# A change to a kernel

A Trainium2 kernel in Tile for eight cores. Each change is traced through the code before it is run; then its result is given, and at the end why.

## The inputs

From the reference program:

~~~python
kernel_name = 'mk_flamingo_gated_d1_seqx_r4_aeed24'
~~~

The reference program's inputs, by name, type and shape, before any split over the cores:

~~~text
x: bfloat16 [16, 256, 256]
ctx_1024: bfloat16 [16, 256, 256]
g_xattn: bfloat16 [1]
g_ffn: bfloat16 [1]
L0_xattn_w_q: bfloat16 [256, 256]
L0_xattn_b_q: bfloat16 [256]
L0_xattn_w_k: bfloat16 [256, 256]
L0_xattn_b_k: bfloat16 [256]
L0_xattn_w_v: bfloat16 [256, 256]
L0_xattn_b_v: bfloat16 [256]
L0_xattn_w_o: bfloat16 [256, 256]
L0_xattn_b_o: bfloat16 [256]
L0_ffn_conf_w: bfloat16 [8, 256]
L0_ffn_conf_b: bfloat16 [8]
L0_ffn_gate_w: bfloat16 [8, 1024, 256]
L0_ffn_up_w: bfloat16 [8, 1024, 256]
L0_ffn_down_w: bfloat16 [8, 256, 1024]
L0_ffn_wealth: bfloat16 [8]
~~~

## The kernel

This version passes the check below. Parts that the changes do not touch are left out, as marked.

~~~python
import concourse.bass as bass
import concourse.tile as tile
from concourse import dve_ops, mybir
from concourse.libnrt import PhysicalAddress
from concourse.replica_groups import get_dma_mask_from_physical, logical_to_physical_core_id
BF = mybir.dt.bfloat16
F16 = mybir.dt.float16
F32 = mybir.dt.float32
I32 = mybir.dt.int32
U32 = mybir.dt.uint32
ALU = mybir.AluOpType
ACTF = mybir.ActivationFunctionType
AX = mybir.AxisListType
PSUM = bass.MemoryType.PSUM
ENGS = [mybir.EngineType.PE, mybir.EngineType.Activation, mybir.EngineType.DVE]
GROUPS = [list(range(8))]
ALL8 = ("core_a", "core_b", "hbm")
def input_shard_spec():
    return {
        "x": (ALL8, None, None),
        "ctx_1024": (ALL8, None, None),
        "L0_ffn_gate_w": (None, ALL8, None),
        "L0_ffn_up_w": (None, ALL8, None),
        "L0_ffn_down_w": (None, None, ALL8),
    }
def kernel(tc, ins, outs):
    nc = tc.nc
    from contextlib import ExitStack
    with ExitStack() as es:
        sb = es.enter_context(tc.tile_pool(name="sb", bufs=1))
        es.enter_context(tc.manual_schedule(engines=set(ENGS) | {mybir.EngineType.Pool}))
        yes = [sb.tile([128, 2, 512], BF, name=f"ye{i}") for i in range(3)]
        identf = sb.tile([128, 128], F32, name="identf")
        ident = sb.tile([128, 128], BF, name="ident")
# ... lines 35 to 38 left out
        p1 = es1.enter_context(tc.tile_pool(name="p1", bufs=1))
        wk = es1.enter_context(tc.tile_pool(name="wk", bufs=2))
        def row(ap):
            return ap.rearrange("(o n) -> o n", o=1)
        x_sb = sb.tile([128, 4, 256], BF, name="x_sb")
        ctx_sb = p1.tile([128, 4, 256], BF, name="ctx_sb")
        wnat = {n: p1.tile([128, 2, 256], BF, name=f"wnat_{n}") for n in "qkvo"}
        gate_sb = p1.tile([128, 8, 256], BF, name="gate_sb")
        up_sb = p1.tile([128, 8, 256], BF, name="up_sb")
        down_sb = p1.tile([128, 8, 2, 128], BF, name="down_sb")
        def load_w(eng, n):
            eng.dma_start(out=wnat[n][:], in_=ins[f"L0_xattn_w_{n}"][:].rearrange("(o p) d -> p o d", p=128))
# ... lines 51 to 54 left out
        misc = sb.tile([1, 32], BF, name="misc")
        nc.vector.memset(misc[:], 0.0)
        conf_sb = sb.tile([8, 256], BF, name="conf_sb")
        brow = {}
        for n in ("q", "k"):
            brow[n] = sb.tile([1, 16, 32], BF, name=f"brow_{n}")
# ... lines 61 to 64 left out
        table = sb.tile([1, 2], F32, name="table")
# ... lines 66 to 73 left out
        bocol = sb.tile([128, 2], BF, name="bocol")
        nc.sync.dma_start(out=bocol[:], in_=ins["L0_xattn_b_o"][:].rearrange("(c p) -> p c", p=128))
        brow["o"] = sb.tile([1, 1, 256], BF, name="brow_o")
        nc.sync.dma_start(out=brow["o"][:, 0, :], in_=row(ins["L0_xattn_b_o"][:]))
        ball = p1.tile([128, 1, 256], BF, name="ball")
# ... lines 79 to 83 left out
        ones = sb.tile([1, 128], BF, name="ones")
        nc.vector.memset(ones[:], 1.0)
        onesf = sb.tile([1, 128], F32, name="onesf")
        nc.vector.memset(onesf[:], 1.0)
        mhalf = sb.tile([128, 2], F32, name="mhalf")
        nc.vector.memset(mhalf[:], -0.5)
        wT = {}
        for n in ("q", "k"):
            wT[n] = p1.tile([128, 2, 16, 32], BF, name=f"wT_{n}")
            nc.vector.memset(wT[n][:], 0.0)
        va, mpad = [], []
        for b in range(2):
            mpad.append(p1.tile([128, 2, 16, 32], BF, name=f"mpad{b}"))
            nc.gpsimd.memset(mpad[b][:], 0.0)
        iota8 = sb.tile([128, 2, 2, 8], F32, name="iota8")
        pre = sb.tile([128, 2, 3, 16], F32, name="pre")
        slots = sb.tile([128, 512], F16, name="slots")
        onesb = sb.tile([128, 128], BF, name="onesb")
        tri = sb.tile([128, 128], BF, name="tri")
        for b in range(2):
            va.append(p1.tile([128, 2, 16, 17], BF, name=f"va{b}"))
        def late_constants():
            for b in range(2):
                nc.gpsimd.memset(va[b][:, :, :, 16:17], 1.0)
            nc.gpsimd.iota(iota8[:], pattern=[[0, 2], [0, 2], [1, 8]], base=0, channel_multiplier=0, allow_small_or_imprecise_dtypes=True)
            nc.gpsimd.memset(pre[:], 0.0)
            nc.gpsimd.iota(slots[:], pattern=[[1, 512]], base=1, channel_multiplier=0, allow_small_or_imprecise_dtypes=True)
            nc.gpsimd.memset(onesb[:], 1.0)
            nc.gpsimd.affine_select(out=tri[:], in_=onesb[:], compare_op=ALU.is_gt, fill=0.0, base=0, pattern=[[1, 128]], channel_multiplier=-1)
            for t_ in yes:
                nc.gpsimd.memset(t_[:], 0.0)
        parcels = [[0], [1], [2, 3], [4, 5], [6, 7]]
        all_p = [sb.tile([128, 8, 768 * len(g)], BF, name=f"all_w{g[0]}") for g in parcels]
        all_w = [all_p[i][:, :, 768 * j:768 * (j + 1)] for i, g in enumerate(parcels) for j in range(len(g))]
        with tc.tile_pool(name="ps1", bufs=1, space=PSUM) as ps:
            def pE(shape=(128, 512), dt=F32):
                return ps.tile(list(shape), dt, name="pE", tag="E", bufs=4)
            def pM():
                return ps.tile([128, 2, 256], F32, name="pM", tag="M", bufs=3)
            bank = ps.tile([128, 512], F32, name="bank", tag="P", bufs=1)
            def ln_stats(src):
                st = wk.tile([128, 2, 6], F32, name="ln_st", tag="ln_st")
                mv = wk.tile([128, 2, 2], F32, name="ln_mv", tag="ln_mv")
                rs = wk.tile([128, 2], F32, name="ln_rs", tag="ln_rs")
                for i in range(2):
                    nc.vector.bn_stats(out=st[:, i, :], in_=src[:, i, :])
                for i in range(2):
                    nc.vector.bn_aggr(out=mv[:, i, :], in_=st[:, i, :])
                nc.vector.tensor_scalar(rs[:], mv[:, :, 1], 1e-5, None, ALU.add)
                nc.gpsimd.tensor_tensor(out=rs[:], in0=rs[:], in1=mhalf[:], op=ALU.pow)
                return mv, rs
            def turn_tokens(dst, src, b):
                pt = pE((128, 2, 256), BF)
                for qt in range(2):
                    for ib in range(2):
                        nc.tensor.transpose(pt[:, ib, qt * 128:(qt + 1) * 128], src[:, 2 * b + qt, ib * 128:(ib + 1) * 128], ident[:])
                nc.scalar.copy(out=dst[:, :, b * 256:(b + 1) * 256], in_=pt[:])
            def turn_w(n, pt):
                for ib in range(2):
                    for ob in range(2):
                        nc.tensor.transpose(pt[:, ib, ob * 128:(ob + 1) * 128], wnat[n][:, ob, ib * 128:(ib + 1) * 128], ident[:])
                if n in ("q", "k"):
                    nc.vector.tensor_copy(out=wT[n][:, :, :, 0:16], in_=pt[:].rearrange("p i (h d) -> p i h d", d=16))
                else:
                    wT[n] = p1.tile([128, 2, 256], BF, name=f"wT_{n}")
                    nc.scalar.copy(out=wT[n][:], in_=pt[:])
            xn = p1.tile([128, 4, 256], BF, name="xn")
            xT = p1.tile([128, 2, 512], BF, name="xT")
            xnT = p1.tile([128, 2, 512], BF, name="xnT")
            ctxT = p1.tile([128, 2, 512], BF, name="ctxT")
            qp = p1.tile([128, 4, 512], BF, name="qp")
            kp = p1.tile([128, 4, 512], BF, name="kp")
            def heat(n, where=None):
                where = bank[:, 384:512] if where is None else where[:, 0, 0:128]
                for _ in range(n):
                    nc.tensor.matmul(where, lhsT=ident[:], rhs=ident[:], start=True, stop=True)
            stats = {0: ln_stats(x_sb[:, 0:2, :])}
            def norm(b, eng=nc.vector):
                mv, rs = stats[b]
                for i in range(2):
                    eng.tensor_scalar(xn[:, 2 * b + i, :], x_sb[:, 2 * b + i, :], mv[:, i, 0:1], rs[:, i:i + 1], ALU.subtract, ALU.mult)
# ... lines 165 to 174 left out
            bcol = sb.tile([128, 8], F32, name="bcol")
            nc.vector.tensor_scalar(bcol[:, 0:4], pcol[:, 0:4], 0.25, None, ALU.mult)
            nc.vector.tensor_copy(out=bcol[:, 4:8], in_=pcol[:, 4:8])
            def proj(n, g, b):
                pe = pE((128, 256))
                bt = slice(b * 256, (b + 1) * 256)
                src, dst, i = (xnT, qp, g) if n == "q" else (ctxT, kp, 4 + g)
                for ib in range(2):
                    nc.tensor.matmul(pe[:], lhsT=wT[n][:, ib, g * 4:(g + 1) * 4, :].rearrange("p h d -> p (h d)"), rhs=src[:, ib, bt], start=(ib == 0), stop=(ib == 1))
                nc.scalar.activation(out=dst[:, g, bt], in_=pe[:], func=ACTF.Identity, bias=bcol[:, i:i + 1], scale=0.25 if n == "q" else 1.0)
# ... lines 185 to 193 left out
            def both(g, b):
                return lambda: (proj("k", g, b), proj("q", g, b))
            def proj_v(b):
                pv = pE((128, 2, 256))
                for kt in range(2):
                    for ib in range(2):
                        nc.tensor.matmul(pv[:, kt, :], lhsT=ctxT[:, ib, b * 256 + kt * 128:b * 256 + (kt + 1) * 128], rhs=wT["v"][:, ib, :], start=(ib == 0), stop=(ib == 1))
                return lambda: nc.vector.tensor_tensor(out=va[b][:, :, :, 0:16], in0=pv[:].rearrange("p t (h d) -> p t h d", d=16),
                                        in1=ball[:].to_broadcast([128, 2, 256]).rearrange("p t (h d) -> p t h d", d=16), op=ALU.add)
            my_p = [(p1 if g[0] < 4 else sb).tile([128, 768 * len(g)], BF, name=f"my_w{g[0]}") for g in parcels]
            my_w = [my_p[i][:, 768 * j:768 * (j + 1)] for i, g in enumerate(parcels) for j in range(len(g))]
            def turn_expert(e, copy, late=False):
                pt = pE((128, 768), BF)
                for ib in range(2):
                    nc.tensor.transpose(pt[:, ib * 128:(ib + 1) * 128], gate_sb[:, e, ib * 128:(ib + 1) * 128], ident[:])
                for ib in range(2):
                    nc.tensor.transpose(pt[:, 256 + ib * 128:256 + (ib + 1) * 128], up_sb[:, e, ib * 128:(ib + 1) * 128], ident[:])
                for ib in range(2):
                    nc.tensor.transpose(pt[:, 512 + ib * 128:512 + (ib + 1) * 128], down_sb[:, e, ib, :], ident[:])
                evac = lambda: copy(out=my_w[e], in_=pt[:])
                return evac if late else evac()
            early = {}
            mpads, pms, qas, pxs, pas, atts = {}, {}, {}, {}, {}, {}
            def at(i):
                return i // 4, i % 4, slice((i // 4) * 256, (i // 4 + 1) * 256)
            def scores(i, jp):
                b, g, bq = at(i)
                for j in (2 * jp, 2 * jp + 1):
                    if (i, j) not in pms:
                        pms[i, j] = pM()
                for qt in range(2):
                    for j in (2 * jp, 2 * jp + 1):
                        r = slice(32 * j, 32 * j + 32)
                        nc.tensor.matmul(pms[i, j][:, qt, :], lhsT=qp[r, g, b * 256 + qt * 128:b * 256 + (qt + 1) * 128], rhs=kp[r, g, bq], start=True, stop=True)
            def rowmax(i, j):
                b, g, bq = at(i)
                nc.vector.tensor_reduce(out=mpad[b][:, :, g * 4 + j, 16:17].rearrange("p t o -> p (t o)"), in_=pms.pop((i, j))[:], axis=AX.X, op=ALU.max, negate=True)
            def turn_max(i):
                b, g, bq = at(i)
                mt = bank[:, 272:400].bitcast(BF)
                for qt in range(2):
                    nc.tensor.transpose(mt[:, qt * 128:(qt + 1) * 128], mpad[b][:, qt, g * 4:(g + 1) * 4, :].rearrange("p h d -> p (h d)"), ident[:])
                qas[i] = mt
            def shift_q(i):
                b, g, bq = at(i)
                mt = qas[i]
                qas[i] = wk.tile([128, 256], BF, name="qa", tag="qa")
                nc.vector.tensor_tensor(out=qas[i][:], in0=mt, in1=qp[:, g, bq], op=ALU.add)
            def exps(i, jp):
                b, g, bq = at(i)
                pes = {j: early.pop((i, j), None) or pE((128, 2, 256)) for j in (2 * jp, 2 * jp + 1)}
                for kb in range(2):
                    for j in pes:
                        r = slice(32 * j, 32 * j + 32)
                        nc.tensor.matmul(pes[j][:, kb, :], lhsT=kp[r, g, b * 256 + kb * 128:b * 256 + (kb + 1) * 128], rhs=qas[i][r, :], start=True, stop=True)
                for j in pes:
                    pxs[i, j] = wk.tile([128, 2, 256], BF, name="pexp", tag="pexp", bufs=8)
                    nc.scalar.activation(out=pxs[i, j][:], in_=pes[j][:], func=ACTF.Exp)
            def weighted(i):
                b, g, bq = at(i)
                if g % 2 == 0:
                    pas[i // 2] = bank[:, 0:272].rearrange("p (q a h d) -> p q a h d", a=2, q=2, h=4)
                pa = pas[i // 2]
                for j in range(4):
                    px = pxs.pop((i, j))
                    for qt in range(2):
                        for kb in range(2):
                            nc.tensor.matmul(pa[:, qt, g % 2, j, :], lhsT=px[:, kb, qt * 128:(qt + 1) * 128], rhs=va[b][:, kb, g * 4 + j, :], start=(kb == 0), stop=(kb == 1))
            rcs = {}
            def invert(i):
                rcs[i] = wk.tile([128, 2, 8, 1], F32, name="rc", tag="rc")
                nc.vector.reciprocal(out=rcs[i][:], in_=pas[i // 2].rearrange("p q a h d -> p q (a h) d")[:, :, :, 16:17])
            def normalise(i):
                b, g, bq = at(i)
                if g == 1:
                    atts[b] = p1.tile([128, 2, 256], BF, name=f"att{b}")
                nc.vector.tensor_tensor(
                    out=atts[b][:, :, (g - 1) * 64:(g + 1) * 64].rearrange("p q (h d) -> p q h d", d=16),
                    in0=pas[i // 2].rearrange("p q a h d -> p q (a h) d")[:, :, :, 0:16], in1=rcs[i][:].to_broadcast([128, 2, 8, 16]), op=ALU.mult)
            cst = {}
            def split3(src, n):
                parts = sb.tile([128, 3, 2, 8], BF, name=f"{n}_parts")
                rest = sb.tile([128, 2, 8], F32, name=f"{n}_rest")
                nc.gpsimd.tensor_copy(out=parts[:, 0], in_=src)
                nc.gpsimd.tensor_tensor(out=rest[:], in0=src, in1=parts[:, 0], op=ALU.subtract)
                nc.gpsimd.tensor_copy(out=parts[:, 1], in_=rest[:])
                nc.gpsimd.tensor_tensor(out=parts[:, 2], in0=rest[:], in1=parts[:, 1], op=ALU.subtract)
                return parts
            def prep0():
                miscf = sb.tile([1, 32], F32, name="miscf")
                nc.scalar.copy(out=miscf[:], in_=misc[:])
                conf_f = sb.tile([8, 256], F32, name="conf_f")
                nm = sb.tile([8, 1], F32, name="nm")
                nc.scalar.activation(out=conf_f[:], in_=conf_sb[:], func=ACTF.Copy, accum_out=nm[:])
                nc.gpsimd.tensor_scalar(nm[:], nm[:], 1.0 / 256.0, None, ALU.mult)
                nc.gpsimd.tensor_scalar(conf_f[:], conf_f[:], nm[:], None, ALU.subtract)
                cst.update(miscf=miscf, conf_f=conf_f)
            def prep12():
                both_p = pE((128, 48))
                nc.tensor.matmul(both_p[:, 0:32], lhsT=onesf[:], rhs=cst["miscf"][:], start=True, stop=True)
                for ib in range(2):
                    nc.tensor.transpose(both_p[:, 32 + ib * 8:40 + ib * 8], cst["conf_f"][:, ib * 128:(ib + 1) * 128], identf[0:8, 0:8])
                confT = sb.tile([128, 2, 8], F32, name="confT")
                nc.scalar.copy(out=confT[:], in_=both_p[:, 32:48].rearrange("p (i e) -> p i e", i=2))
                tg = sb.tile([128, 2], F32, name="tg")
                nc.scalar.activation(out=tg[:], in_=both_p[:, 0:2], func=ACTF.Tanh)
                cbw = sb.tile([128, 2, 8], F32, name="cbw")
                nc.scalar.copy(out=cbw[:, 0, :], in_=both_p[:, 8:16])
                nc.scalar.activation(out=cbw[:, 1, :], in_=both_p[:, 16:24], func=ACTF.Copy, scale=0.5)
                cst.update(tg=tg, cbw=cbw, confp=split3(confT[:], "conf"))
            def prep3x():
                pw = pE((128, 5, 8))
                for t in range(4):
                    for i, (ib, n) in enumerate((ib, n) for ib in range(2) for n in range(3)):
# ... lines 308 to 310 left out
                lx = sb.tile([128, 4, 8], F32, name="lx")
                nc.scalar.copy(out=lx[:], in_=pw[:, 0:4, :])
                lb = sb.tile([128, 1, 8], F32, name="lb")
                nc.scalar.activation(out=lb[:, 0, :], in_=pw[:, 4, :], func=ACTF.Copy, scale=cst["tg"][:, 0:1])
                nc.gpsimd.tensor_tensor(out=lx[:], in0=lx[:], in1=lb[:].to_broadcast([128, 4, 8]), op=ALU.add)
                cst.update(lx=lx)
            def prep3w():
                pw = pE((128, 2, 8))
                for db in range(2):
                    for i, (ob, n) in enumerate((ob, n) for ob in range(2) for n in range(3)):
                        nc.tensor.matmul(pw[:, db, :], lhsT=wnat["o"][:, ob, db * 128:(db + 1) * 128], rhs=cst["confp"][:, n, ob, :], start=(i == 0), stop=(i == 5))
                lw = sb.tile([128, 2, 8], F32, name="lw")
                nc.scalar.copy(out=lw[:], in_=pw[:])
                cst.update(wcp=split3(lw[:], "wc"))
            x1 = sb.tile([128, 4, 256], F32, name="x1")
            xb = sb.tile([128, 4, 256], BF, name="xb")
            w12 = sb.tile([128, 4, 2], F32, name="w12")
            oh = sb.tile([128, 4, 2, 8], BF, name="oh")
            sel = sb.tile([128, 4, 8], BF, name="sel")
            warm = sb.tile([128, 2], F32, name="warm")
            aTs, lns, tops, dws, pts = {}, {}, {}, {}, {}
            def out0(b, halves=(0, 1)):
                if halves[0] == 0:
                    pts[b] = pE((128, 2, 256), BF)
                    aTs[b] = wk.tile([128, 2, 256], BF, name="aT", tag="aT")
                for ib in halves:
                    for qt in range(2):
                        nc.tensor.transpose(pts[b][:, ib, qt * 128:(qt + 1) * 128], atts[b][:, qt, ib * 128:(ib + 1) * 128], ident[:])
                nc.scalar.copy(out=aTs[b][:, halves[0]:halves[-1] + 1], in_=pts[b][:, halves[0]:halves[-1] + 1])
            def out1(b):
                po = pM()
                nc.tensor.matmul(po[:], lhsT=ones[:], rhs=brow["o"][:].to_broadcast([1, 2, 256]), start=True, stop=False)
                def rest():
                    for ib in range(2):
                        for qt in range(2):
                            nc.tensor.matmul(po[:, qt, :], lhsT=aTs[b][:, ib, qt * 128:(qt + 1) * 128], rhs=wT["o"][:, ib, :], start=False, stop=(qt == 1 and ib == 1))
                        yield
                    for t in range(2):
                        nc.vector.scalar_tensor_tensor(out=x1[:, 2 * b + t, :], in0=po[:, t, :], scalar=cst["tg"][:, 0:1], in1=x_sb[:, 2 * b + t, :], op0=ALU.mult, op1=ALU.add)
                        yield
                    st = wk.tile([128, 2, 6], F32, name="ln_st", tag="ln_st")
                    mv = wk.tile([128, 2, 2], F32, name="ln_mv", tag="ln_mv")
                    rs = wk.tile([128, 2], F32, name="ln_rs", tag="ln_rs")
# ... lines 354 to 359 left out
                    yield
                    nc.vector.tensor_scalar(rs[:], mv[:, :, 1], 1e-5, None, ALU.add)
                    nc.gpsimd.tensor_tensor(out=rs[:], in0=rs[:], in1=mhalf[:], op=ALU.pow)
                return rest()
            def out2a(b):
                tg, cbw, lx = cst["tg"], cst["cbw"], cst["lx"]
                ts = slice(2 * b, 2 * b + 2)
                pl = ps.tile([128, 2, 8], F32, name="pl", tag="M", bufs=3)
                for i in range(2):
                    for m, (ib, n) in enumerate((ib, n) for ib in range(2) for n in range(3)):
                        nc.tensor.matmul(pl[:, i, :], lhsT=aTs[b][:, ib, i * 128:(i + 1) * 128], rhs=cst["wcp"][:, n, ib, :], start=(m == 0), stop=(m == 5))
                bids = wk.tile([128, 2, 8], F32, name="bids", tag="bids")
                tops[b] = bids
                def rest():
                    nc.vector.scalar_tensor_tensor(out=bids[:], in0=pl[:], scalar=tg[:, 0:1], in1=lx[:, ts, :], op0=ALU.mult, op1=ALU.add)
                    yield
                    mv, rs = lns[b]
                    for i in range(2):
                        nc.vector.scalar_tensor_tensor(out=bids[:, i, :], in0=bids[:, i, :], scalar=rs[:, i:i + 1], in1=cbw[:, 0, :], op0=ALU.mult, op1=ALU.add)
                    nc.scalar.activation(out=bids[:], in_=bids[:], func=ACTF.Tanh, scale=0.5)
                    if b == 0:
                        nb = wk.tile([128, 2], F32, name="nb", tag="nb")
                        nc.vector.scalar_tensor_tensor(out=nb[:], in0=mv[:, :, 0], scalar=-1.0, in1=rs[:], op0=ALU.mult, op1=ALU.mult)
                        for i in range(2):
                            nc.scalar.activation(out=xb[:, i, :], in_=x1[:, i, :], func=ACTF.Identity, bias=nb[:, i:i + 1], scale=rs[:, i:i + 1])
                return rest()
            def second_norm(b, eng, which):
                mv, rs = lns[b]
                for i in which:
                    eng.tensor_scalar(xb[:, 2 * b + i, :], x1[:, 2 * b + i, :], mv[:, i, 0:1], rs[:, i:i + 1], ALU.subtract, ALU.mult)
            def out3(b):
                tg, cbw = cst["tg"], cst["cbw"]
                bids = tops[b]
                ts = slice(2 * b, 2 * b + 2)
                nc.vector.scalar_tensor_tensor(out=bids[:], in0=bids[:], scalar=1.0, in1=cbw[:, 1:2, :].to_broadcast([128, 2, 8]), op0=ALU.add, op1=ALU.mult)
                yield
                top = wk.tile([128, 2, 8], F32, name="top", tag="top")
                idx = wk.tile([128, 2, 8], U32, name="idx", tag="idx")
                for i in range(2):
                    nc.vector.max(out=top[:, i, :], in_=bids[:, i, :])
                yield
                for i in range(2):
                    nc.vector.max_index(out=idx[:, i, :], in_max=top[:, i, :], in_values=bids[:, i, :])
                yield
                idxf = wk.tile([128, 2, 2, 1], F32, name="idxf", tag="idxf")
# ... lines 405 to 407 left out
                yield
                nc.vector.tensor_tensor(out=sel[:, ts, :], in0=oh[:, ts, 0, :], in1=oh[:, ts, 1, :], op=ALU.add)
                dw = dws[b] = sb.tile([128, 2, 1], F32, name=f"dw{b}")
                nc.vector.tensor_tensor(out=dw[:], in0=top[:, :, 1:2], in1=top[:, :, 0:1], op=ALU.subtract)
                nc.scalar.activation(out=dw[:], in_=dw[:], func=ACTF.Exp)
                if b == 1:
                    second_norm(b, nc.vector, (1,))
                    nc.scalar.activation(out=warm[:], in_=dw[:, :, 0], func=ACTF.Silu)
            def weights(b):
                ts = slice(2 * b, 2 * b + 2)
                dw = dws[b]
                one = wk.tile([128, 2, 1], F32, name="one", tag="one")
                nc.gpsimd.memset(one[:], -1.0)
                nc.gpsimd.tensor_scalar(w12[:, ts, 0:1], dw[:], 1.0, None, ALU.add)
                nc.gpsimd.tensor_tensor(out=w12[:, ts, 0:1], in0=w12[:, ts, 0:1], in1=one[:], op=ALU.pow)
                nc.gpsimd.tensor_tensor(out=w12[:, ts, 1:2], in0=dw[:], in1=w12[:, ts, 0:1], op=ALU.mult)
                nc.gpsimd.tensor_scalar(w12[:, ts, :], w12[:, ts, :], cst["tg"][:, 1:2], None, ALU.mult)
            rk = sb.tile([128, 4, 8], F32, name="rk")
            pos = sb.tile([128, 4, 2], F32, name="pos")
            ns = sb.tile([128, 4, 8], I32, name="ns")
            cnt = sb.tile([128, 2, 8], F32, name="cnt")
            rk7 = sb.tile([128, 2], F32, name="rk7")
            ns7 = sb.tile([128, 2], I32, name="ns7")
            base = sb.tile([128, 2, 1, 8], F32, name="base")
            def rank(b):
                ts = slice(2 * b, 2 * b + 2)
                pn = pE((128, 2, 8))
                for t in range(2):
                    nc.tensor.matmul(pn[:, 1, :], lhsT=onesb[:], rhs=sel[:, 2 * b + t, :], start=(t == 0), stop=(t == 1))
                for t in range(2 * b + 2):
                    nc.tensor.matmul(pn[:, 0, :], lhsT=onesb[:], rhs=sel[:, t, :], start=(t == 0), stop=(t == 2 * b + 1))
                prk = pM()[:, 0, 0:16].rearrange("p (t e) -> p t e", e=8)
                nc.tensor.matmul(prk, lhsT=tri[:], rhs=sel[:, ts, :], start=True, stop=False)
                for t in range(2 * b):
                    nc.tensor.matmul(prk, lhsT=onesb[:], rhs=sel[:, t:t + 1, :].to_broadcast([128, 2, 8]), start=False, stop=False)
                nc.tensor.matmul(prk[:, 1, :], lhsT=onesb[:], rhs=sel[:, 2 * b, :], start=False, stop=True)
                def rest():
                    if b == 1:
                        nc.vector.tensor_scalar(ns[:, 0, :], pn[:, 0, :], 1.0, None, ALU.max)
                    nc.vector.scalar_tensor_tensor(out=rk[:, ts, :], in0=prk, scalar=1.0, in1=sel[:, ts, :], op0=ALU.add, op1=ALU.mult)
                    nc.vector.tensor_copy(out=pre[:, b, 0, 8:16], in_=pn[:, 1, :])
                return rest
            def place(b):
                add = lambda o, i, j: nc.gpsimd.tensor_tensor(out=o, in0=i, in1=j, op=ALU.add)
                add(pre[:, b, 1, 8:16], pre[:, b, 0, 7:15], pre[:, b, 0, 6:14])
                add(pre[:, b, 2, 8:16], pre[:, b, 1, 8:16], pre[:, b, 1, 6:14])
                add(base[:, b, 0, :], pre[:, b, 2, 8:16], pre[:, b, 2, 4:12])
                nc.gpsimd.tensor_copy(out=ns[:, 2 + b, :], in_=base[:, b, 0, :])
                if b == 0:
                    nc.gpsimd.tensor_copy(out=ns[:, 1, :], in_=pre[:, 0, 0, 8:16])
            def spots(b):
                ts = slice(2 * b, 2 * b + 2)
                add = lambda o, i, j: nc.gpsimd.tensor_tensor(out=o, in0=i, in1=j, op=ALU.add)
                if b == 1:
                    nc.gpsimd.tensor_tensor(out=base[:, 1, 0, :], in0=base[:, 1, 0, :], in1=pre[:, 0, 0, 8:16], op=ALU.subtract)
                pl = wk.tile([128, 2, 1, 8], F32, name="pl", tag="pl")
                prod = wk.tile([128, 2, 2, 8], F32, name="prod", tag="prod")
                add(pl[:, :, 0, :], rk[:, ts, :], base[:, b].to_broadcast([128, 2, 8]))
                nc.gpsimd.tensor_tensor(out=prod[:], in0=oh[:, ts], in1=pl[:].to_broadcast([128, 2, 2, 8]), op=ALU.mult)
                for i in (4, 2, 1):
                    add(prod[:, :, :, 0:i], prod[:, :, :, 0:i], prod[:, :, :, i:2 * i])
                nc.gpsimd.tensor_copy(out=pos[:, ts, :], in_=prod[:, :, :, 0])
            wselT = [sb.tile([128, 4, 256], BF, name=f"wselT{b}") for b in range(2)]
            halves = {}
            def weigh(b, t, k):
                if k == 0:
                    halves[b, t] = sb.tile([128, 2, 512], BF, name=f"half{b}{t}")
                nc.vector.tensor_scalar(halves[b, t][:, k, :], slots[:], pos[:, 2 * b + t, k:k + 1], w12[:, 2 * b + t, k:k + 1], ALU.is_equal, ALU.mult)
            def turn(b, c, pt):
                for t in range(2):
                    for k in range(2):
                        nc.tensor.matmul(pt[:, t * 128:(t + 1) * 128], lhsT=halves[b, t][:, k, c * 128:(c + 1) * 128], rhs=ident[:], start=(k == 0), stop=(k == 1))
                nc.scalar.copy(out=wselT[b][:, c, :], in_=pt[:])
            comm = ExitStack()
            def run(*streams):
                streams = list(streams)
                while streams:
                    for g in list(streams):
                        if next(g, streams) is streams:
                            streams.remove(g)
            def start():
                cst["cc"] = comm.enter_context(tc.collective(replica_groups=GROUPS, shared_outs=[w[:] for w in all_p], sems=len(parcels)))
            def send(k):
                cc = cst["cc"]
                inc = cc.remote_dma_broadcast_einops(all_p[k][:], my_p[k][:], remote_sem=cc.sems[k], repeat="R p f -> S p R f")
                cc.wait_inc(cc.sems[k], inc, acquire=[all_p[k][:]])
            def expert(e):
                return lambda: turn_expert(e, nc.scalar.copy)
            scores(0, 0)
            rowmax(0, 0)
# ... lines 498 to 504 left out
            rowmax(0, 3)
            turn_w("o", pE((128, 2, 256), BF))
            turn_max(0)
            rowmax(1, 0)
            heat(3)
            prep0()
            def one(n, g, b):
                return lambda: proj(n, g, b)
            fills = {
                0: ([one("k", 3, 0)], [one("q", 3, 0), lambda: turn_tokens(xnT, xn, 1)]),
                1: ([one("k", 0, 1)], [one("q", 0, 1), prep12]),
                2: ([one("k", 1, 1)], [one("q", 1, 1), lambda: turn_tokens(xT, x_sb, 0)]),
                3: ([one("k", 2, 1)], [one("q", 2, 1), lambda: turn_tokens(xT, x_sb, 1)]),
                4: ([one("k", 3, 1)], [one("q", 3, 1), lambda: out0(0)]),
                5: ([expert(0), start, lambda: send(0)], [prep3x]),
                6: ([lambda: cst.update(x1_0=out1(0)), lambda: next(cst["x1_0"]), lambda: next(cst["x1_0"])], [prep3w, lambda: cst.update(x1_1=out1(1))]),
            }
            for i in range(7):
# ... lines 523 to 528 left out
                if i in (0, 3):
                    add_v = proj_v(i // 3)
                early[i, 2] = pE((128, 2, 256))
                heat(4, early[i, 2])
                rowmax(i + 1, 2)
                if i > 0 and i % 2 == 0:
                    invert(i - 1)
                exps(i, 1)
                if i < 6:
                    scores(i + 2, 0)
                rowmax(i + 1, 3)
                if i > 0 and i % 2 == 0:
                    normalise(i - 1)
                if i in (0, 3):
# ... lines 543 to 586 left out
            run(picks0)
            rank0 = rank(0)
            send(3)
            for e in range(6, 8):
# ... lines 591 to 600 left out
            comm.close()
            rank(1)()
        why = "counts of 512 tokens, clamped to 1 or more, and their prefix sums"
        def load(ap, lim, engines):
            return nc.values_load_multi_w_load_instructions(ap, engines=engines, min_val=lim[0], max_val=lim[1], skip_runtime_bounds_check_because=why)[1]
        regs = {eng: [eng.shape_register(e) for e in range(8)] for eng in (nc.vector, nc.tensor, nc.scalar)}
        def sizes(e):
            num = load(ns[0:1, 0, e:e + 4], (1, 512), ENGS)
            for eng in regs:
                eng.move_shape(regs[eng][e:e + 4], [[(1, n)] for n in num])
        ps = es.enter_context(tc.tile_pool(name="ps2", bufs=1, space=PSUM, reuse_waits="tile"))
        yps = [ps.tile([128, 512], F32, name=f"yps{ob}", tag=f"y{ob}", bufs=1) for ob in range(2)]
        for ob in range(2):
            nc.tensor.matmul(yps[ob][:], lhsT=onesb[:], rhs=slots[:], start=True, stop=True)
        sizes(0)
        place(1)
        POOL = [mybir.EngineType.Pool]
        def offsets(e):
            return [list(load(ns[0:1, i, e:e + 4], (0, 512 if i > 1 else 256), POOL)) for i in (1, 2, 3)]
        n0, off0, off1 = offsets(0)
        spots(1)
        nc.gpsimd.tensor_scalar(ns7[:], pre[:, :, 0, 15], 1.0, None, ALU.max)
        nc.gpsimd.tensor_scalar(rk7[:], rk[:, 2:4, 7], pre[:, 0, 0, 15:16], None, ALU.subtract)
        weights(1)
        es1.close()
        p2 = es.enter_context(tc.tile_pool(name="p2", bufs=1, reuse_waits="tile"))
        w2 = es.enter_context(tc.tile_pool(name="w2", bufs=2, reuse_waits="tile"))
        yc = [[p2.tile([128, 768], BF, name=f"yc{b}{ob}") for ob in range(2)] for b in range(2)]
        picks, xgs = {}, {}
        tiles = [range(4)] * 7 + [range(2), range(2, 4)]
        def shaped(ap, eng, e):
            return ap.shape_from_register(regs[eng][e % 8])
        def mark(e, which):
            if 0 in which:
                picks[e] = w2.tile([128, 4, 512], BF, name="picks", tag="picks", bufs=2)
            for t in which:
                if t in tiles[e]:
                    key = rk7[:, t - 2:t - 1] if e == 8 else rk[:, t, e:e + 1]
                    nc.vector.tensor_scalar(shaped(picks[e][:, t, :], nc.vector, e), shaped(slots[:], nc.vector, e), key, None, ALU.is_equal)
        def gather(e):
            px = [ps.tile([128, 512], F32, name="px", tag=tg_, bufs=3) for tg_ in "gu"]
            xgs[e] = w2.tile([128, 2, 512], BF, name="xg", tag="xg", bufs=3)
            for ib in range(2):
                for t in tiles[e]:
                    nc.tensor.matmul(shaped(px[ib][:], nc.tensor, e), lhsT=xb[:, t, ib * 128:(ib + 1) * 128], rhs=shaped(picks[e][:, t, :], nc.tensor, e), start=(t == tiles[e][0]), stop=(t == tiles[e][-1]))
                if e == 0 and ib == 1:
                    sizes(4)
                if ib == 0:
                    nc.scalar.activation(out=shaped(xgs[e][:, 0, :], nc.scalar, e), in_=shaped(px[0][:], nc.scalar, e), func=ACTF.Copy)
            return lambda: nc.vector.tensor_copy(out=shaped(xgs[e][:, 1, :], nc.vector, e), in_=shaped(px[1][:], nc.vector, e))
        mark(0, range(4))
        gather(0)()
        pend = []
        def down(e, r, h):
            for ob in range(2):
                nc.tensor.matmul(shaped(yps[ob][:], nc.tensor, e), lhsT=all_w[min(e, 7)][:, r, 512 + ob * 128:512 + (ob + 1) * 128], rhs=shaped(h[:], nc.tensor, e), start=(r == 0), stop=(r == 7))
            if r == 7 and e >= 7:
                b = e - 7
                for ob in range(2):
                    copy = (nc.vector.tensor_copy, nc.scalar.copy)[ob]
                    copy(out=yc[b][ob][:, bass.ds(last[ob][b], 256)], in_=yps[ob][:, 0:256])
            elif r == 7:
                ye = yes[e % 3]
                nc.scalar.activation(out=shaped(ye[:, 0, :], nc.scalar, e), in_=shaped(yps[0][:], nc.scalar, e), func=ACTF.Copy)
                nc.vector.tensor_copy(out=shaped(ye[:, 1, :], nc.vector, e), in_=shaped(yps[1][:], nc.vector, e))
                for ob in range(2):
                    nc.gpsimd.tensor_copy(out=yc[0][ob][:, bass.ds(off0[e], 256)], in_=ye[:, ob, 0:256])
                    nc.gpsimd.tensor_copy(out=yc[1][ob][:, bass.ds(off1[e], 256)], in_=ye[:, ob, bass.ds(n0[e], 256)])
        todo = [(b, t, k) for b in range(2) for t in range(2) for k in range(2)]
        weighs = dict(zip([(1, 1), (2, 1), (2, 3), (3, 1), (3, 3), (4, 1), (4, 3), (5, 1)], todo))
        turns = dict(zip([(5, 3), (5, 6), (6, 1), (6, 4), (6, 6), (7, 1), (7, 3), (7, 5)], [(b, c) for b in range(2) for c in range(4)]))
        comm = ExitStack()
        yn = [p2.tile([128, 4, 256], BF, name=f"yn{b}") for b in range(2)]
        res = [p2.tile([128, 256], BF, name=f"res{q}") for q in range(4)]
        ov = outs[0][:].rearrange("(r q) (t p) d -> p q t r d", r=8, p=128)
        every = [all_p[q // 2][:].rearrange("p r c -> p (r c)")[:, 2048 * (q % 2):2048 * (q % 2) + 2048].rearrange("p (r d) -> p r d", d=256) for q in range(4)]
        def tokens(b):
            for cp in range(2):
                pt = ps.tile([128, 2, 256], BF, name="pyn", tag="gu"[cp], bufs=3)
                for ob in range(2):
                    for c in range(2):
                        nc.tensor.transpose(pt[:, c, ob * 128:(ob + 1) * 128], yc[b][ob][:, (2 * cp + c) * 128:(2 * cp + c + 1) * 128], ident[:])
                (nc.scalar.copy if cp else nc.vector.tensor_copy)(out=yn[b][:, 2 * cp:2 * cp + 2, :], in_=pt[:])
        def result(b, t):
            q = 2 * b + t
            po = ps.tile([128, 256], F32, name="po", tag="gu"[t], bufs=3)
            for c in range(4):
                nc.tensor.matmul(po[:], lhsT=wselT[b][:, c, t * 128:(t + 1) * 128], rhs=yn[b][:, c, :], start=(c == 0), stop=(c == 3))
            nc.vector.tensor_tensor(out=res[q][:], in0=po[:], in1=x1[:, q, :], op=ALU.add)
            nc.sync.dma_start(out=ov[:, b, t, 0, :], in_=res[q][:])
        def collect(b):
            if b == 0:
                cst["cc"] = comm.enter_context(tc.collective(replica_groups=GROUPS, shared_outs=[w[:] for w in all_p[:2]], sems=4))
            cc = cst["cc"]
            for arm in tc.SwitchCoreId([mybir.EngineType.Pool], n=256):
                rank = arm.logical % 8
                first = arm.logical - rank
                phys = [logical_to_physical_core_id(first + r, arm.node_id_4, trn_type="TRN2") for r in range(8)]
                dst = PhysicalAddress.from_phys(phys[0])
                masks = [get_dma_mask_from_physical(p, phys[0]) for p in phys]
                if rank == 0 and b == 0:
                    cc.wait_entry_barrier(synchronizes=every)
                for q in (2 * b, 2 * b + 1):
                    if rank == 0:
                        cc.wait_inc(cc.sems[q], sum(m.bit_count() for m in masks[1:]), acquire=[every[q]])
                    else:
                        cc.remote_dma(every[q][:, rank, :], res[q][:], remote_sem=cc.sems[q], pid=dst.pnc, routing_id=dst.rid, dma_engine_mask=masks[rank])
        def store(b):
            for q in (2 * b, 2 * b + 1):
                for h in range(2):
                    (nc.sync, nc.scalar if b else nc.sync)[h].dma_start(out=ov[:, b, q % 2, 1 + 4 * h:5 + 3 * h, :], in_=every[q][:, 1 + 4 * h:5 + 3 * h, :])
        ends = {2: lambda: tokens(0), 3: lambda: result(0, 0), 4: lambda: (result(0, 1), collect(0), store(0))}
        for e in range(9):
            if e == 3:
                num = load(ns7[0:1, 0:2], (1, 256), ENGS)
                for eng in regs:
                    eng.move_shape([regs[eng][7], regs[eng][0]], [[(1, n)] for n in num])
                for old, new in zip((n0, off0, off1), offsets(4)):
                    old.extend(new)
            if e == 5:
                DVE_, ACT_ = [mybir.EngineType.DVE], [mybir.EngineType.Activation]
                last = [[load(ns[0:1, i, 7:8], (0, 512), q)[0] for i in (2, 3)] for q in (DVE_, ACT_)]
            for r in range(8):
                pg = ps.tile([128, 512], F32, name="pg", tag="g", bufs=3)
                pu = ps.tile([128, 512], F32, name="pu", tag="u", bufs=3)
                for ib in range(2):
                    for half, acc in enumerate((pg, pu)):
                        nc.tensor.matmul(shaped(acc[:], nc.tensor, e), lhsT=all_w[min(e, 7)][:, r, half * 256 + ib * 128:half * 256 + (ib + 1) * 128], rhs=shaped(xgs[e][:, ib, :], nc.tensor, e), start=(ib == 0), stop=(ib == 1))
                sg = w2.tile([128, 512], BF, name="sg", tag="sg", bufs=4)
                nc.scalar.activation(out=shaped(sg[:], nc.scalar, e), in_=shaped(pg[:], nc.scalar, e), func=ACTF.Silu)
                h = w2.tile([128, 512], BF, name="h", tag="h", bufs=6)
# ... lines 732 to 734 left out
                while len(pend) > keep:
                    down(*pend.pop(0))
                if e == 0 and r < 4:
                    mark(1, (r,))
                elif e < 7 and r >= 4:
                    mark(e + 2, (r - 4,))
                if e < 8 and r == 4:
                    rest = gather(e + 1)
                if e < 8 and r == 4:
                    rest()
                if (e, r) in weighs:
                    weigh(*weighs[e, r])
                if (e, r) in turns:
                    b, c = turns[e, r]
                    turn(b, c, ps.tile([128, 256], F32, name="pwT", tag="g", bufs=3))
                if e == 8 and r in ends:
                    ends[r]()
        while pend:
            down(*pend.pop(0))
        tokens(1)
        for t in range(2):
            result(1, t)
        collect(1)
        store(1)
        comm.close()
~~~

## The check

Each version is built for the chip and then run in the instruction-level simulator with its race detector on. The run must end, and the outputs must be finite and agree with the reference within bounds. A version can fail by a data race, a semaphore race, a deadlock, NaN or inf, wrong values, a read of memory that it has not written, or a refusal by the build. The simulator fills memory that was never written with NaN and refuses most reads of bytes that still belong to an earlier tile. Tile gives a tile its slot at its first write; tiles of one tag take their slots in the order in which the code first writes them, while other ready work may be reordered; a deadlock over slots is found when the kernel is built.

## Change 1, to the kernel above

~~~diff
--- before.py
+++ after.py
@@ -426,16 +426,20 @@
             pos = sb.tile([128, 4, 2], F32, name="pos")
             ns = sb.tile([128, 4, 8], I32, name="ns")
             cnt = sb.tile([128, 2, 8], F32, name="cnt")
-            rk7 = sb.tile([128, 2], F32, name="rk7")
-            ns7 = sb.tile([128, 2], I32, name="ns7")
+            rk7 = sb.tile([128, 1], F32, name="rk7")
+            sum7 = sb.tile([128, 2], F32, name="sum7")
+            ns7 = sb.tile([128, 3], I32, name="ns7")
             base = sb.tile([128, 2, 1, 8], F32, name="base")
             def rank(b):
                 ts = slice(2 * b, 2 * b + 2)
-                pn = pE((128, 2, 8))
+                pn = pE((128, 3, 8))
                 for t in range(2):
                     nc.tensor.matmul(pn[:, 1, :], lhsT=onesb[:], rhs=sel[:, 2 * b + t, :], start=(t == 0), stop=(t == 1))
                 for t in range(2 * b + 2):
                     nc.tensor.matmul(pn[:, 0, :], lhsT=onesb[:], rhs=sel[:, t, :], start=(t == 0), stop=(t == 2 * b + 1))
+                if b == 1:
+                    for t in range(3):
+                        nc.tensor.matmul(pn[:, 2, :], lhsT=onesb[:], rhs=sel[:, t, :], start=(t == 0), stop=(t == 2))
                 prk = pM()[:, 0, 0:16].rearrange("p (t e) -> p t e", e=8)
                 nc.tensor.matmul(prk, lhsT=tri[:], rhs=sel[:, ts, :], start=True, stop=False)
                 for t in range(2 * b):
@@ -446,6 +450,9 @@
                         nc.vector.tensor_scalar(ns[:, 0, :], pn[:, 0, :], 1.0, None, ALU.max)
                     nc.vector.scalar_tensor_tensor(out=rk[:, ts, :], in0=prk, scalar=1.0, in1=sel[:, ts, :], op0=ALU.add, op1=ALU.mult)
                     nc.vector.tensor_copy(out=pre[:, b, 0, 8:16], in_=pn[:, 1, :])
+                    if b == 1:
+                        nc.vector.tensor_copy(out=sum7[:, 0:1], in_=pn[:, 2, 7:8])
+                        nc.vector.tensor_copy(out=sum7[:, 1:2], in_=pn[:, 0, 7:8])
                 return rest
             def place(b):
                 add = lambda o, i, j: nc.gpsimd.tensor_tensor(out=o, in0=i, in1=j, op=ALU.add)
@@ -619,15 +626,17 @@
             return [list(load(ns[0:1, i, e:e + 4], (0, 512 if i > 1 else 256), POOL)) for i in (1, 2, 3)]
         n0, off0, off1 = offsets(0)
         spots(1)
-        nc.gpsimd.tensor_scalar(ns7[:], pre[:, :, 0, 15], 1.0, None, ALU.max)
-        nc.gpsimd.tensor_scalar(rk7[:], rk[:, 2:4, 7], pre[:, 0, 0, 15:16], None, ALU.subtract)
+        nc.gpsimd.tensor_tensor(out=ns7[:, 2:3], in0=base[:, 1, 0, 7:8], in1=sum7[:, 0:1], op=ALU.add)
+        nc.gpsimd.tensor_tensor(out=rk7[:], in0=rk[:, 3, 7:8], in1=sum7[:, 0:1], op=ALU.subtract)
+        nc.gpsimd.tensor_tensor(out=sum7[:, 1:2], in0=sum7[:, 1:2], in1=sum7[:, 0:1], op=ALU.subtract)
+        nc.gpsimd.tensor_scalar(ns7[:, 0:2], sum7[:], 1.0, None, ALU.max)
         weights(1)
         es1.close()
         p2 = es.enter_context(tc.tile_pool(name="p2", bufs=1, reuse_waits="tile"))
         w2 = es.enter_context(tc.tile_pool(name="w2", bufs=2, reuse_waits="tile"))
         yc = [[p2.tile([128, 768], BF, name=f"yc{b}{ob}") for ob in range(2)] for b in range(2)]
         picks, xgs = {}, {}
-        tiles = [range(4)] * 7 + [range(2), range(2, 4)]
+        tiles = [range(4)] * 7 + [range(3), range(3, 4)]
         def shaped(ap, eng, e):
             return ap.shape_from_register(regs[eng][e % 8])
         def mark(e, which):
@@ -635,7 +644,7 @@
                 picks[e] = w2.tile([128, 4, 512], BF, name="picks", tag="picks", bufs=2)
             for t in which:
                 if t in tiles[e]:
-                    key = rk7[:, t - 2:t - 1] if e == 8 else rk[:, t, e:e + 1]
+                    key = rk7[:] if e == 8 else rk[:, t, e:e + 1]
                     nc.vector.tensor_scalar(shaped(picks[e][:, t, :], nc.vector, e), shaped(slots[:], nc.vector, e), key, None, ALU.is_equal)
         def gather(e):
             px = [ps.tile([128, 512], F32, name="px", tag=tg_, bufs=3) for tg_ in "gu"]
@@ -655,10 +664,14 @@
             for ob in range(2):
                 nc.tensor.matmul(shaped(yps[ob][:], nc.tensor, e), lhsT=all_w[min(e, 7)][:, r, 512 + ob * 128:512 + (ob + 1) * 128], rhs=shaped(h[:], nc.tensor, e), start=(r == 0), stop=(r == 7))
             if r == 7 and e >= 7:
-                b = e - 7
-                for ob in range(2):
-                    copy = (nc.vector.tensor_copy, nc.scalar.copy)[ob]
-                    copy(out=yc[b][ob][:, bass.ds(last[ob][b], 256)], in_=yps[ob][:, 0:256])
+                for b in range(2 if e == 7 else 1):
+                    for ob in range(2):
+                        n0_, o0, o1, o2 = last[ob]
+                        copy = (nc.vector.tensor_copy, nc.scalar.copy)[ob]
+                        if e == 8:
+                            copy(out=yc[1][ob][:, bass.ds(o2, 128)], in_=yps[ob][:, 0:128])
+                        else:
+                            copy(out=yc[b][ob][:, bass.ds((o0, o1)[b], 256)], in_=yps[ob][:, bass.ds(n0_, 256) if b else slice(0, 256)])
             elif r == 7:
                 ye = yes[e % 3]
                 nc.scalar.activation(out=shaped(ye[:, 0, :], nc.scalar, e), in_=shaped(yps[0][:], nc.scalar, e), func=ACTF.Copy)
@@ -670,26 +683,27 @@
         weighs = dict(zip([(1, 1), (2, 1), (2, 3), (3, 1), (3, 3), (4, 1), (4, 3), (5, 1)], todo))
         turns = dict(zip([(5, 3), (5, 6), (6, 1), (6, 4), (6, 6), (7, 1), (7, 3), (7, 5)], [(b, c) for b in range(2) for c in range(4)]))
         comm = ExitStack()
-        yn = [p2.tile([128, 4, 256], BF, name=f"yn{b}") for b in range(2)]
+        yn = [p2.tile([128, 4, 256], BF, name=f"yn{b}") for b in range(3)]
         res = [p2.tile([128, 256], BF, name=f"res{q}") for q in range(4)]
         ov = outs[0][:].rearrange("(r q) (t p) d -> p q t r d", r=8, p=128)
         every = [all_p[q // 2][:].rearrange("p r c -> p (r c)")[:, 2048 * (q % 2):2048 * (q % 2) + 2048].rearrange("p (r d) -> p r d", d=256) for q in range(4)]
-        def tokens(b):
+        def tokens(n):
+            b = min(n, 1)
             for cp in range(2):
                 pt = ps.tile([128, 2, 256], BF, name="pyn", tag="gu"[cp], bufs=3)
                 for ob in range(2):
                     for c in range(2):
                         nc.tensor.transpose(pt[:, c, ob * 128:(ob + 1) * 128], yc[b][ob][:, (2 * cp + c) * 128:(2 * cp + c + 1) * 128], ident[:])
-                (nc.scalar.copy if cp else nc.vector.tensor_copy)(out=yn[b][:, 2 * cp:2 * cp + 2, :], in_=pt[:])
+                (nc.scalar.copy if cp else nc.vector.tensor_copy)(out=yn[n][:, 2 * cp:2 * cp + 2, :], in_=pt[:])
         def result(b, t):
             q = 2 * b + t
             po = ps.tile([128, 256], F32, name="po", tag="gu"[t], bufs=3)
             for c in range(4):
-                nc.tensor.matmul(po[:], lhsT=wselT[b][:, c, t * 128:(t + 1) * 128], rhs=yn[b][:, c, :], start=(c == 0), stop=(c == 3))
+                nc.tensor.matmul(po[:], lhsT=wselT[b][:, c, t * 128:(t + 1) * 128], rhs=yn[b + b * t][:, c, :], start=(c == 0), stop=(c == 3))
             nc.vector.tensor_tensor(out=res[q][:], in0=po[:], in1=x1[:, q, :], op=ALU.add)
             nc.sync.dma_start(out=ov[:, b, t, 0, :], in_=res[q][:])
-        def collect(b):
-            if b == 0:
+        def collect(qs):
+            if qs[0] == 0:
                 cst["cc"] = comm.enter_context(tc.collective(replica_groups=GROUPS, shared_outs=[w[:] for w in all_p[:2]], sems=4))
             cc = cst["cc"]
             for arm in tc.SwitchCoreId([mybir.EngineType.Pool], n=256):
@@ -698,28 +712,28 @@
                 phys = [logical_to_physical_core_id(first + r, arm.node_id_4, trn_type="TRN2") for r in range(8)]
                 dst = PhysicalAddress.from_phys(phys[0])
                 masks = [get_dma_mask_from_physical(p, phys[0]) for p in phys]
-                if rank == 0 and b == 0:
+                if rank == 0 and qs[0] == 0:
                     cc.wait_entry_barrier(synchronizes=every)
-                for q in (2 * b, 2 * b + 1):
+                for q in qs:
                     if rank == 0:
                         cc.wait_inc(cc.sems[q], sum(m.bit_count() for m in masks[1:]), acquire=[every[q]])
                     else:
                         cc.remote_dma(every[q][:, rank, :], res[q][:], remote_sem=cc.sems[q], pid=dst.pnc, routing_id=dst.rid, dma_engine_mask=masks[rank])
-        def store(b):
-            for q in (2 * b, 2 * b + 1):
+        def store(qs):
+            for q in qs:
                 for h in range(2):
-                    (nc.sync, nc.scalar if b else nc.sync)[h].dma_start(out=ov[:, b, q % 2, 1 + 4 * h:5 + 3 * h, :], in_=every[q][:, 1 + 4 * h:5 + 3 * h, :])
-        ends = {2: lambda: tokens(0), 3: lambda: result(0, 0), 4: lambda: (result(0, 1), collect(0), store(0))}
+                    (nc.sync, nc.scalar if q == 3 else nc.sync)[h].dma_start(out=ov[:, q // 2, q % 2, 1 + 4 * h:5 + 3 * h, :], in_=every[q][:, 1 + 4 * h:5 + 3 * h, :])
+        ends = {2: lambda: tokens(0), 3: lambda: result(0, 0), 4: lambda: (result(0, 1), collect((0, 1)), store((0, 1))), 5: lambda: tokens(1), 6: lambda: (result(1, 0), collect((2,)), store((2,)))}
         for e in range(9):
             if e == 3:
-                num = load(ns7[0:1, 0:2], (1, 256), ENGS)
+                num = load(ns7[0:1, 0:2], (1, 384), ENGS)
                 for eng in regs:
                     eng.move_shape([regs[eng][7], regs[eng][0]], [[(1, n)] for n in num])
                 for old, new in zip((n0, off0, off1), offsets(4)):
                     old.extend(new)
             if e == 5:
                 DVE_, ACT_ = [mybir.EngineType.DVE], [mybir.EngineType.Activation]
-                last = [[load(ns[0:1, i, 7:8], (0, 512), q)[0] for i in (2, 3)] for q in (DVE_, ACT_)]
+                last = [[load(ns[0:1, i, 7:8], (0, 512 if i > 1 else 256), q)[0] for i in (1, 2, 3)] + [load(ns7[0:1, 2:3], (0, 512), q)[0]] for q in (DVE_, ACT_)]
             for r in range(8):
                 pg = ps.tile([128, 512], F32, name="pg", tag="g", bufs=3)
                 pu = ps.tile([128, 512], F32, name="pu", tag="u", bufs=3)
@@ -751,9 +765,8 @@
                     ends[r]()
         while pend:
             down(*pend.pop(0))
-        tokens(1)
-        for t in range(2):
-            result(1, t)
-        collect(1)
-        store(1)
+        tokens(2)
+        result(1, 1)
+        collect((3,))
+        store((3,))
         comm.close()
~~~

### Trace

1. The diff, in order.
 - `rk7` shrinks to [128,1], `sum7` [128,2] F32 is new, and `ns7` grows to three I32 columns.
 - `pn` becomes (128,3,8), still one bank of tag E. For b=1 a third group fills `pn[:, 2, :]` over tiles 0 to 2, and two DVE copies fill `sum7`.
 - Pool computes `ns7[:, 2:3]`, `rk7`, `sum7[:, 1:2]` and `ns7[:, 0:2]` after `spots(1)`.
 - `tiles` for passes 7 and 8 become range(3) and range(3,4), and `mark` uses `rk7[:]`.
 - `down` writes both `yc` halves at e=7 and 128 columns at e=8.
 - `yn` gains a third tile, and `tokens(n)` and `result` index it.
 - `collect`/`store` take lists of q, and two more `ends` run at (8,5) and (8,6).
 - The limit of `ns7[0:1, 0:2]` rises to 384, and `last` holds four values per engine.

2. `rank(1)`. The groups in `pn` run in turn: column 1 (tiles 2,3), column 0 (tiles 0..3), column 2 (tiles 0,1,2, start at t=0, stop at t=2). Does the third start spoil the earlier columns? The Trainium skill's PSUM page says `first_mm` clears bits, not data, and both earlier groups have finished accumulating. They keep their sums. For b=0, column 2 is neither written nor read. The span is 24 fp32 = 96 bytes, within 2 KiB.

3. `sum7`. After the copies, sum7[0] = S, expert 7's count over tiles 0..2, and sum7[1] = T, its total. Both copies have one PSUM input and an fp32 SBUF output, legal on DVE. `rank(1)()` is called before the Pool lines, so each column has a writer before its read. Pool touches only SBUF here.

4. Pool arithmetic. Is `base[:, 1, 0, 7:8]` still the plain prefix? `spots(1)` has subtracted `pre[:, 0, 0, 8:16]`, so it holds P1 - N0. Adding S = N0 + c2 gives P1 + c2, where tile 3's rows begin in batch 1's list. Example: N0=60, c2=30, c3=20, P1=462: base is 402, S is 90, the result 492, and 492+20=512. `sum7[:, 1:2]` becomes T-S = 20, and `ns7[:, 0:2]` = (90, 20). The update of `sum7[:, 1:2]` comes before the max and after the reads of column 0. Whole numbers below 2^24 survive fp32 exactly, and the I32 output takes them. All operands are [128,1], or [128,2] for the last.

5. Keys. The `prk` for tile 3 adds `sel` of tiles 0, 1 and 2, so `rk[:, 3, 7]` is a global rank from S+1 to T. Subtracting S gives 1..20. Unselected tokens have rk=0, giving at most 0, and `slots` begins at 1, so none match. Pass 7 uses `rk` directly: ranks 1..90 over tiles 0..2.

6. Shape registers. At e=3, registers 7 and 0 receive (90, 20), at most 384 and 128, inside (1,384). `mark(7)` writes t=0,1,2 at e=5, r=4..6, before `gather(7)` at (6,4). `mark(8)` allocates at (6,4) and writes t=3 at (6,7), before `gather(8)` at (7,4). Does gather read unwritten picks? It iterates over `tiles[e]`: 0,1,2 with start at 0 and stop at 2, then only 3 with both flags. No missing tile is read.

7. `down` at e=7. For b=0 it copies yps[0:256] to `yc[0]` at P0. For b=1 it copies yps[60:316] to `yc[1]` at 462. Bounds: N0 is at most 256, so the read ends by 512; P1 is at most 512, so the write ends by 768. Columns past 90 in `yps` hold older experts' values or the initial onesb-by-slots product, which covered all 512: finite. For e=8, yps[0:128] goes to 492..620; at worst 512+128=640. The 20 valid columns replace stale ones. `last[ob]` unpacks as N0, P0, P1, o2, matching i=1,2,3 plus `ns7[0:1, 2:3]`; ob=0 takes DVE's registers with the vector copy, ob=1 ACT's with the scalar copy. Each engine reads its own bank of `yps`. PE's (8,0) down overwrites both; Tile's dependency holds it behind both reads.

8. Early `tokens(1)` at (8,5). Are columns 0..511 of `yc[1]` written? Experts 0..6 write 256 each at their prefix. Expert 7's batch count is at most 256, so P1 is at least 256 and its copy reaches 512 or further. Has `down(7,7)` been issued by then? The `keep` line is left out, but `tokens(0)` at (8,2) already needs expert 7's batch 0 values from that same call in the passing kernel, so it precedes r=5. Columns 492..511 are stale for tile 3 in `yn[1]`; `result(1, 0)` multiplies them by wselT[1][..., 0:128], tile 2's selection, zero there. Finite times zero is zero.

9. Final `tokens(2)` and `result(1, 1)`. Index `b + b*t` gives 0,0,1,2. `yn[2]` is written by `tokens(2)` after the last pend is drained, so it includes expert 7's tile 3. `wselT[1]`'s last turn is at (7,5), ahead of both results.

10. PSUM slots. Two "g" and two "u" requests are added around (8,5) and (8,6). Does PE wait on something behind itself? A `pyn` slot waits for readers of an older `pg`, `pu` or `po`, whose activations and vector operations come earlier in the code. The `po` reader follows its matmuls at once. No cycle forms; the banks remain 3+3+2=8.

11. Communication. `collect((2,))` enters no new collective; it uses the context and entry barrier made at (8,4). sems[2] and sems[3] each serve one q, with the same sum over seven peers. Can Rank 0's Pool block needed work? After e=6 `down` uses no Pool, so only the later collects follow. Peers send `res[2]` without waiting for anything from rank 0's wait, so SP's later stores also drain. `every[2]` (elements 0..2047 of `all_p[1]`) is disjoint from `every[3]`; its store follows the acquiring wait. Those bytes held expert 1's weights, last read at e=1.

12. `store`. q//2 and q%2 give (1,0) for 2 and (1,1) for 3; h slices 1:5 and 5:8 cover the peers' rows. q=2 now uses sync for both halves, which changes only the issuing queue. The printed SBUF tiles with `yn[2]` (2 KiB more) come to roughly 180 KiB at most, well under 208.

13. Weighing. No fault was found. The riskiest new access is reading `yc[1]` before tile 3's pass: `bass.ds((o0, o1)[b], 256)` fills it to column 512, and tile 2's selection zeros the stale part. Remaining doubt lies with builder limits such as registers for the four loaded values, on which the Trainium skill does not say. The forecast is a pass.

Verdict before the run: it passes the check (chance of passing: 86 in 100).

### Result

The version was refused by the build.

~~~text
AssertionError: tensor_tensor on nc.gpsimd: an integer add needs in0, in1 and out of one dtype, got dt.float32, dt.float32 and dt.int32 (neuron-cc: NCC_EBIR028 "Integer TensorTensor operation add requires matching dtypes for all operands"); convert first, or use nc.vector.tensor_tensor
~~~

## Trying a fix

The message refuses a Pool `tensor_tensor` add whose inputs are float32 and whose output is int32. The change adds exactly one such line: `out=ns7[:, 2:3]`, where `ns7` is I32, with `base[:, 1, 0, 7:8]` and `sum7[:, 0:1]`, both F32. An integer output makes it an integer add, which needs one dtype for all three operands. The `rk7` and `sum7` subtractions are F32 throughout, and `ns7[:, 0:2]` is written by `tensor_scalar`, so neither repeats the slip. A repair can add in F32 and convert separately. `base[:, 1, 0, 7:8]` can hold the sum, since its printed readers, `place(1)` and `spots(1)`, come earlier. A `tensor_copy` then converts it, as `place` does for `ns`. Moving the add to DVE would also build, but needs another cross-engine dependency.

~~~diff
--- before.py
+++ after.py
@@ -627,5 +627,6 @@
         n0, off0, off1 = offsets(0)
         spots(1)
-        nc.gpsimd.tensor_tensor(out=ns7[:, 2:3], in0=base[:, 1, 0, 7:8], in1=sum7[:, 0:1], op=ALU.add)
+        nc.gpsimd.tensor_tensor(out=base[:, 1, 0, 7:8], in0=base[:, 1, 0, 7:8], in1=sum7[:, 0:1], op=ALU.add)
+        nc.gpsimd.tensor_copy(out=ns7[:, 2:3], in_=base[:, 1, 0, 7:8])
         nc.gpsimd.tensor_tensor(out=rk7[:], in0=rk[:, 3, 7:8], in1=sum7[:, 0:1], op=ALU.subtract)
         nc.gpsimd.tensor_tensor(out=sum7[:, 1:2], in0=sum7[:, 1:2], in1=sum7[:, 0:1], op=ALU.subtract)
~~~

The add now has F32 operands only, and the conversion uses a form the passing kernel already builds. The in-place update covers identical elements, and Tile orders the copy after it. The sum remains P1 + c2, a whole number of at most 512, so conversion is exact. No tile grows. The remaining risk is a fault hidden behind this refusal: space for `yn[2]`, registers for `last`, or the third `SwitchCoreId`. None shows in the printed code, so a pass is likely. Chance of passing: 83 in 100.

The patched version passed the check.

The run confirms that the refusal is gone and that the patched version passes the check; it was not run on a chip. The patch cures the fault and gives up only the batch-relative value in `base[:, 1, 0, 7:8]`, which no later printed line reads. A Pool `tensor_scalar` add straight into `ns7[:, 2:3]` is another possible mend. That an add on DVE "would also build" was not tested; the message offers it.

## Why change 1 failed

The build's rule decides: a Pool `tensor_tensor` add with an I32 output needs one dtype throughout. The Trainium skill's GPSIMD page gives the background: the exact, wrapping integer add takes one 32-bit integer dtype for both inputs and the output, and the ordinary elementwise path computes in fp32. Before the change, the printed Pool lines filled I32 tiles only by `tensor_copy` and `tensor_scalar`, so the rule never came into play there.

On a chip. The build refuses this version, so no program exists and nothing reaches a chip.

The trace in hindsight. Step 4 went wrong. It checks order and values and closes the matter of dtype with "the I32 output takes them". That was assumed for every instruction alike, with no look at which Pool instruction writes `ns7[:, 2:3]`.

The printed kernel held a hint. `place` first adds into F32 `base`, then runs `nc.gpsimd.tensor_copy(out=ns[:, 2 + b, :], in_=base[:, b, 0, :])`. The replaced line `nc.gpsimd.tensor_scalar(ns7[:], pre[:, :, 0, 15], 1.0, None, ALU.max)` was a `tensor_scalar`. Those lines marked the new form as untested; the refusal itself is the builder's rule. Step 13 put the remaining doubt on registers for four loaded values, which the patched version also loads.

Step 10 miscounts the added PSUM requests. `tokens(1)` asks for one "g" and one "u" tile and `result(1, 0)` for one "g" tile, so two "g" requests and one "u" are added there, not two of each. The refusal does not turn on this.

Step 12's "roughly 180 KiB" has no sum behind it and should not have been stated. The arithmetic of step 4 (402, 90, 492, 20) recounts correctly.

To carry over. When a change adds a Pool `tensor_tensor` add, compare the declared dtypes of in0, in1 and out: with an I32 output, all three must match. An existing `tensor_scalar` or `tensor_copy` that converts F32 to I32 does not show that a `tensor_tensor` may.
